# A change to a kernel

A Trainium2 kernel in raw Bass. Each change is traced through the code before it is run; then its result is given, and at the end why.

## The inputs

From the reference program:

~~~python
kernel_name = 'mk_seq_preln_d2_jaxref_r8_3e2ecb'
~~~

The reference program's inputs, by name, type and shape:

~~~text
L0_attn_inputs: float32 [4, 512, 128]
L0_attn_A: float32 [128]
L0_attn_BC: float32 [128, 128]
L0_ffn_wqkv: float32 [2, 128, 1536]
L0_ffn_q_scale: float32 [2, 64]
L0_ffn_k_scale: float32 [2, 64]
L0_ffn_wo: float32 [2, 512, 128]
L0_ffn_ln_g: float32 [2, 128]
L0_ffn_ln_b: float32 [2, 128]
L0_ffn_w1: float32 [2, 128, 682]
L0_ffn_b1: float32 [2, 682]
L0_ffn_w2: float32 [2, 341, 128]
L0_ffn_b2: float32 [2, 128]
L1_attn_Wq: float32 [128, 128]
L1_attn_bq: float32 [128]
L1_attn_Wk: float32 [128, 128]
L1_attn_bk: float32 [128]
L1_attn_Wv: float32 [128, 1024]
L1_attn_bv: float32 [1024]
L1_attn_gamma: float32 [128]
L1_attn_beta: float32 [128]
L1_ffn_gate_w: float32 [128, 32]
L1_ffn_shared_gate_w: float32 [128, 256]
L1_ffn_shared_up_w: float32 [128, 256]
L1_ffn_shared_down_w: float32 [256, 128]
L1_ffn_routed_gate_w: float32 [32, 128, 256]
L1_ffn_routed_up_w: float32 [32, 128, 256]
L1_ffn_routed_down_w: float32 [32, 256, 128]
~~~

## The kernel

This version passes the check below. Parts that the changes do not touch are left out, as marked.

~~~python
import concourse.bass as bass
from concourse import mybir
from contextlib import ExitStack
FP = mybir.dt.float32
BF = mybir.dt.bfloat16
I32 = mybir.dt.int32
U32 = mybir.dt.uint32
ALU = mybir.AluOpType
ACT = mybir.ActivationFunctionType
AX = mybir.AxisListType
P = 128
BATCH, SEQ = 4, 512
TOK = BATCH * SEQ
NT = SEQ // P
TILES = TOK // P
EPS = 1e-5
BANK = 512
LAYERS, HEADS, DH, WIN = 2, 8, 64, 64
INNER = HEADS * DH
HP = HEADS // 2
BLOCKS = LAYERS * BATCH
NTILES = NT * BLOCKS
HID, HC = 341, 3
HW = -(-HID // HC)
VW = DH + 1
H1, DK = 8, 16
GRP = 8
VG = P // GRP
PARTS = 6
RUNS = ((0, 0, 0, 3), (3, 0, 1, 2), (5, 0, 2, 1))
LEAD = 22
DRAIN_MAX = 8
KS = PARTS * DK
NSH = 3
EXP, INTER = 32, 256
IC = INTER // P
PER = 4
HALF = P // PER
# ... lines 39 to 45 stand in the diff
ROW = P + 1
NEG = -1e30
def head_at(j):
    return 2 * (j % HP) + j // HP
def build(nc, A, out):
    with ExitStack() as ctx:
        def sb(name, shape, dt=FP):
            return ctx.enter_context(nc.sbuf_tensor(name, shape, dt))
        def sem(name):
            return ctx.enter_context(nc.semaphore(name))
        region_w = sb("region_w", [P, EXP * EW + 88])
        region_a, region_d = region_w[:, 0:EXP * 2 * INTER], region_w[:, EXP * 2 * INTER:]
        region_b = sb("region_b", [P, 10400])
        region_r = sb("region_r", [P, 2 * 4096])
        sizes = {"region_a": EXP * 2 * INTER, "region_d": EXP * IC * P + 88, "region_b": 10400, "region_r": 2 * 4096}
        homes = {"region_a": region_a, "region_d": region_d, "region_b": region_b, "region_r": region_r}
        used = dict.fromkeys(sizes, 0)
        def part(region, width, dt=FP):
            name = next(n for n in homes if homes[n] is region)
            at = used[name]
            used[name] = at + width
            assert used[name] <= sizes[name], (name, used[name])
            return region[:, at:at + width]
        KZW = WIN + SEQ
        kT = [part(region_a, HP * KZW).rearrange("p (h t) -> p h t", h=HP) for _ in range(2)]
        v_al = [part(region_a, NT * HEADS * VW).rearrange("p (t h d) -> p t h d", t=NT, h=HEADS) for _ in range(2)]
# ... lines 72 to 78 stand in the diff
        hnT = part(region_a, SEQ)
        wqkv = [part(region_d, 3 * INNER) for _ in range(LAYERS)]
        wo = [part(region_d, 4 * P).rearrange("p (c n) -> p c n", c=4) for _ in range(LAYERS)]
        w1 = [part(region_d, 2 * HC * HW).rearrange("p (g c n) -> p g c n", g=2, c=HC) for _ in range(LAYERS)]
        w2 = [part(region_d, HC * P).rearrange("p (c n) -> p c n", c=HC) for _ in range(LAYERS)]
        tab_c, tab_s = (part(region_d, LAYERS * NT * 2 * DH).rearrange("p (l t z d) -> p l t z d", l=LAYERS, t=NT, z=2)
                        for _ in range(2))
        v_off = [part(region_b, NT * HEADS * VW).rearrange("p (t h d) -> p t h d", t=NT, h=HEADS) for _ in range(2)]
        sdiff = [part(region_b, HEADS * P).rearrange("p (h k) -> p h k", h=HEADS) for _ in range(2)]
        act = part(region_b, HC * SEQ)[0:HW].rearrange("p (c t) -> p c t", c=HC)
        qn = [part(region_b, 2 * INNER) for _ in range(2)]
        hs = part(region_b, SEQ).rearrange("p (t n) -> p t n", t=NT)
        rot = [part(region_r, 2 * INNER) for _ in range(2)]
        rotb = [part(region_r, 2 * INNER) for _ in range(2)]
        o_sb = [part(region_r, INNER) for _ in range(2)]
        ybase = part(region_r, SEQ).rearrange("p (t c) -> p t c", t=NT)
        y_late = [part(region_r, SEQ).rearrange("p (t c) -> p t c", t=NT) for _ in range(2)]
        xr = sb("xr", [P, TILES, P])
        y = [sb(f"y{s}", [P, NT, P]) for s in range(2)] + y_late
        hT = [sb(f"hT{s}", [P, SEQ]) for s in range(2)]
        pts = [sb(f"pts{i}", [P, HEADS, P]) for i in range(2)]
        rot_b = sb("rot_b", [P, 2 * INNER])
        hT_scan = [rot_b[:, s * SEQ:(s + 1) * SEQ] for s in range(2)]
        oT = [sb(f"oT{i}", [P, 4, P]) for i in range(2)]
        warm = sb("warm", [P, 1])
        ident = sb("ident", [P, P])
        ident_b = sb("ident_b", [P, P], BF)
        down_one = sb("down_one", [P, P])
        carry = sb("carry", [P, P])
        mask_b = sb("mask_b", [P, 2, P], BF)
        a_col = sb("a_col", [P, 1])
        bc_w = sb("bc_w", [P, P])
        ln_gb = sb("ln_gb", [P, LAYERS, 2])
        b1 = sb("b1", [HW, LAYERS, 2, HC])
        b2 = sb("b2", [P, LAYERS, P])
        stats = [sb(f"stats{i}", [P, NT, 6]) for i in range(2)]
        mv = [sb(f"mv{i}", [P, NT, 2]) for i in range(2)]
        rstd = [sb(f"rstd{i}", [P, NT]) for i in range(2)]
        ssum = sb("ssum", [P, 2 * HEADS])
        ssum_c = [sb(f"ssum_c{i}", [P, 2 * HEADS]) for i in range(2)]
        nbias = [sb(f"nbias{i}", [P, NT]) for i in range(2)]
        zero4 = sb("zero4", [P, NT])
        var_eps = [sb(f"var_eps{i}", [P, NT]) for i in range(2)]
        eps = sb("eps", [P, NT])
        neg_half = sb("neg_half", [P, 2 * HEADS])
        rnorm = sb("rnorm", [P, 2 * HEADS])
        smx = [sb(f"smx{i}", [P, HEADS]) for i in range(2)]
        orec = [sb(f"orec{i}", [P, 2, 4]) for i in range(2)]
        V1_AT = 28 * 2 * INTER
        def stack(region, at):
            return region[:, at:at + H1 * SEQ // 2].bitcast(BF).rearrange("p (h t) -> p h t", h=H1)
        half_st = H1 * SEQ // 2
# ... lines 131 to 137 left out
        z1, xn1 = y[0], [hT[0], region_r[:, 0:SEQ], hT[0], hT[0]]
        qk_late = [pts[0][:, i * 4:(i + 1) * 4, :].rearrange("p h q -> p (h q)") for i in range(2)]
        qk_f = [[rot_b[:, i * SEQ:(i + 1) * SEQ] for i in range(2)]] + [qk_late] * (BATCH - 1)
# ... lines 141 to 157 left out
        parts_dram = nc.dram_tensor("parts_dram", (2, 3, P, SEQ), BF).ap()
        wx = region_w[:, 0:EXP * EW].rearrange("p (e n) -> p e n", e=EXP)
        rows_m = region_b[:, half_st:half_st + TILES * ROW].rearrange("p (t c) -> p t c", t=TILES)
        h_m, row_id = rows_m[:, :, 0:P], rows_m[:, :, P:ROW].bitcast(U32)
# ... lines 162 to 171 left out
        rows_in = [pts[1][:, i, :] for i in range(AHEAD)]
# ... lines 173 to 176 left out
        ys = [region_r[:, 7424 + i * P:7424 + (i + 1) * P] for i in range(AHEAD)]
        warm2 = hT[1][:, 448:449]
        row_ids = region_r[:, 1536:1536 + PAIRS].bitcast(U32)
        rmax, rev2, esc, score, slot_f = (region_r[:, 1568 + i * TILES:1568 + (i + 1) * TILES] for i in range(5))
        slot_i = region_r[:, 1648:1664].bitcast(U32)
        exp_of = region_r[0:1, 1856:1856 + PER * PAIRS].bitcast(I32)
# ... lines 183 to 193 left out
        xs_dram = nc.dram_tensor("xs_dram", (SLOT_ROWS, ROW), FP).ap()
# ... lines 195 to 201 left out
        S = {n: sem(n) for n in (
# ... lines 203 to 207 left out
            "hnT_mm", "hnT_sb", "up_mm", "gelued", "acted", "down_mm", "y_out", "stored")}
        x_in = [sem(f"x_in{b}") for b in range(BATCH)]
        v_off_in = [sem(f"v_off_in{t}") for t in range(NT)]
        T = {n: sem("l1_" + n) for n in (
            "w_in", "wv_in", "wv", "q_bias", "vv", "ones_row", "zero", "ones", "xn_mm", "xn_sb", "qk_mm", "v_mm", "v_sb", "part", "rest", "parts", "stored",
# ... lines 213 to 215 left out
        M = {n: sem("moe_" + n) for n in (
            "zeros", "zeroed", "w_x", "w_in", "w_gate", "lg_used", "tri", "hT_mm", "hT_sb", "logits", "step", "rmax", "esc", "hot", "ranked",
            "row_mm", "rank_read", "slots", "counted", "scaled", "up_mm", "silu", "acted", "down_mm", "x4s", "scattered",
            "w_one", "w_two", "ids_in", "xT_mm", "xT_sb", "gu_mm", "r_silu", "r_act", "actT_mm", "actT_sb", "y_mm", "y_sb")}
        xs_in = [sem(f"moe_xs_in{i}") for i in range(AHEAD)]
        ys_out = [sem(f"moe_ys_out{i}") for i in range(AHEAD)]
        block = ctx.enter_context(nc.Block())
        def l1_steps():
# ... lines 224 to 249 left out
            yield from (("s_up", 0, 0), ("end", last, 0), ("silu", 0, 0), ("rstat", last, 0), ("scatter", 1, 0), ("scatter", 2, 0),
# ... lines 251 to 254 left out
                        ("s_up", 3, 0), ("silu", 3, 0), ("gate", 2, 1), ("add", 0, 0), ("add", 1, 0), ("row", 0, 0),
                        ("s_up", 3, 1), ("silu", 3, 1), ("gate", 3, 0), ("s_down", 2, 0), ("copies", 0, 0), ("gate", 3, 1),
                        ("s_down", 3, 0), ("copies", 1, 0), ("add", 2, 0), ("copies", 2, 0), ("add", 3, 0))
# ... lines 258 to 264 left out
        def layer_steps():
# ... lines 266 to 278 left out
            for i in range(NTILES):
# ... lines 280 to 312 left out
                if t == 3:
                    yield from of(BLOCKS, ("base", k))
# ... lines 315 to 347 left out
            yield from (("base", b), ("up", m - 3))
# ... lines 349 to 393 left out
        def turned(n, half):
# ... lines 395 to 397 left out
            return dst, src, tab_s[:, k // BATCH, t, :, half * 32:half * 32 + 32].unsqueeze(2).to_broadcast([P, 2, HEADS, 32])
# ... lines 399 to 401 left out
        def _(sp):
            def x_load(b):
                sp.dma_start(xr[:, b * NT:(b + 1) * NT, :], A["x"][b * SEQ:(b + 1) * SEQ, :].rearrange("(t p) c -> p t c", p=P))\
# ... lines 405 to 433 left out
                need(sp, v_off_in[t], 16 * (2 if t else 1) * k)
                if t:
                    sp.dma_start(v_off[p][0:WIN, t], v_al[p][WIN:P, t - 1]).then_inc(v_off_in[t], 16)
                sp.dma_start(v_off[p][WIN:P, t], v_al[p][0:WIN, t]).then_inc(v_off_in[t], 16)
            chunks = [2 * c for c in (5, 6, 7, 8, 11, 12, 13, 14, 15, 0, 3, 4, 1, 2, 10, 9)]
            def l1(what, b, i):
                g = 16 * b + i
                if what == "wv":
                    sp.wait_ge(S["rotated"], NTILES)
                    sp.dma_start(wv_raw, A["wv"]).then_inc(T["wv_in"], 16)
                    sp.dma_start(bv_raw, A["bv"].partition_broadcast(P)).then_inc(T["wv_in"], 16)
                if what == "probs" and g == 48:
                    sp.wait_ge(T["f_mm"], 48)
                    for dst, src in ((consts, A["consts"]), (tri_f, A["tri"]), (sg, A["sg"]), (su, A["su"]),
                                     (sd, A["sd"].rearrange("(c p) n -> p c n", p=P))):
                        sp.dma_start(dst, src).then_inc(M["w_in"], 16)
                if what == "probs" and i in (0, 3, 6, 13):
                    e0 = chunks.pop(0)
                    need(sp, T["ex"], g)
                    if e0 == 20:
                        sp.wait_ge(T["v_sb"], BATCH)
                    if e0 == 18:
                        sp.wait_ge(T["pv"], 8 * (BATCH - 1))
                    sp.dma_start(wx[:, e0:e0 + 2, :], A["wx"][:, e0:e0 + 2, :]).then_inc(M["w_x"], 16)
                if what == "split":
                    if b:
                        sp.wait_ge(st_in[b - 1], 16 * 2 * len(RUNS))
                    for z in range(2):
                        sp.wait_ge(T["parts"], 2 * b + z + 1)
                        sp.dma_start(parts_dram[z, :, :, :].rearrange("r p t -> p r t"), qk_parts[b][z]).then_inc(T["stored"], 16)
                if what == "load":
                    sp.wait_ge(T["stored"], 32 * (b + 1))
                    if b < 2:
                        sp.wait_ge(S["o_mm"], NTILES - (0 if b else NT))
                    if b == 2:
                        sp.wait_ge(T["v_mm"], b)
                    for row, at_q, at_k, n in RUNS:
                        for z, (st, at) in enumerate(((qst, at_q), (kst, at_k))):
                            sp.dma_start(st[b][row * DK:(row + n) * DK, :, :],
                                         parts_dram[z, at:at + n, :, :].rearrange("r (d h) t -> (r d) h t", h=H1))\
                              .then_inc(st_in[b], 16)
                if what == "shift":
                    sp.wait_ge(T["ms_sb"], b + 1)
                    for j in range(NSH):
                        sp.dma_start(qst[b][KS + j:KS + j + 1, :, :].rearrange("p h (q t) -> p (h q) t", q=NT),
                                     shift_p[:, j, :]).then_inc(sh_in[b], 16)
            for what, n in layer_steps():
                if what == "l1":
                    l1(*n)
                if what == "v":
# ... lines 484 to 492 stand in the diff
            for k in range(BATCH):
# ... lines 494 to 500 stand in the diff
            for r in range(AHEAD):
                sp.dma_start(rows_in[r], xs_dram[r * P:(r + 1) * P, 0:P]).then_inc(xs_in[r], 16)
            sp.dma_start(row_ids, xs_dram[:, P:ROW].bitcast(U32).rearrange("(j p) c -> p (j c)", p=P),
                         allow_slow_non_contiguous=True).then_inc(M["ids_in"], 16)
            for b in range(BATCH):
                sp.wait_ge(M["x4s"], b + 1)
                rows = out[b * SEQ:(b + 1) * SEQ, :].rearrange("(t p) c -> p t c", p=P)
                sp.dma_start(rows, xr[:, b * NT:(b + 1) * NT, :]).then_inc(S["stored"], 16)
            for j in range(PAIRS - AHEAD):
                sp.wait_ge(M["xT_mm"], j + 1)
                sp.dma_start(rows_in[j % AHEAD], xs_dram[(j + AHEAD) * P:(j + AHEAD + 1) * P, 0:P]).then_inc(xs_in[j % AHEAD], 16)
            for r in range(AHEAD):
                sp.wait_ge(ys_out[r], 16 * (PAIRS // AHEAD))
        @block.gpsimd
        def _(pool):
            g = nc.gpsimd
            g.memset(ident[:, :], 0.0).then_inc(S["idn"], 1)
            pool.wait_ge(S["idn"], 1)
            g.affine_select(out=ident[:, :], in_=ident[:, :], compare_op=ALU.not_equal, fill=1.0,
                            base=0, pattern=[[-1, P]], channel_multiplier=1).then_inc(S["idn"], 1)
            g.memset(eps[:, :], EPS).then_inc(S["idn"], 1)
            g.memset(neg_half[:, :], -0.5).then_inc(S["idn"], 1)
            pool.wait_ge(S["idn"], 4)
            def power(m):
                pool.wait_ge(S["ln_mv"], m + 1)
                g.tensor_tensor(var_eps[m % 2][:, :], mv[m % 2][:, :, 1], eps[:, 0:NT], ALU.add).then_inc(S["ln_eps"], 1)
                pool.wait_ge(S["ln_eps"], m + 1)
                g.tensor_tensor(rstd[m % 2][:, :], var_eps[m % 2][:, :], neg_half[:, 0:NT], ALU.pow)\
                 .then_inc(S["ln_rstd"], 1)
            def shift_of(m):
                i = by_act.index(m)
                pool.wait_ge(S["ln_rstd"], m + 1)
                if i == 0:
                    g.memset(zero4[:, :], 0.0).then_inc(S["ln_neg"], 1)
                    pool.wait_ge(S["ln_neg"], 1)
                g.tensor_tensor(nbias[m % 2][:, :], mv[m % 2][:, :, 0], rstd[m % 2][:, :], ALU.mult).then_inc(S["ln_neg"], 1)
                pool.wait_ge(S["ln_neg"], 2 * i + 2)
                g.tensor_tensor(nbias[m % 2][:, :], zero4[:, :], nbias[m % 2][:, :], ALU.subtract).then_inc(S["ln_neg"], 1)
            def constants():
                g.memset(down_one[:, :], 0.0).then_inc(S["idn"], 1)
                g.memset(carry[:, :], 0.0).then_inc(S["idn"], 1)
                pool.wait_ge(S["idn"], 6)
                g.affine_select(out=down_one[:, :], in_=down_one[:, :], compare_op=ALU.not_equal, fill=1.0,
                                base=1, pattern=[[-1, P]], channel_multiplier=1).then_inc(S["idn"], 1)
                g.affine_select(out=carry[:, :], in_=carry[:, :], compare_op=ALU.not_equal, fill=1.0,
                                base=1 - P, pattern=[[-1, P]], channel_multiplier=1).then_inc(S["idn"], 1)
                for p in range(2):
                    g.memset(kT[p][:, :, 0:WIN], 0.0).then_inc(S["zero_p"], 1)
                    g.memset(v_off[p][0:WIN, 0, :, :], 0.0).then_inc(S["zero_p"], 1)
# ... lines 550 to 556 stand in the diff
                g.tensor_tensor(rnorm[:, :], ssum_c[n % 2][:, :], neg_half[:, :], ALU.pow).then_inc(S["rnormed"], 1)
            def rotate(n):
                pool.wait_ge(S["normed"], n + 1)
                need(pool, S["rotated"], n - 1)
                for half in range(2):
                    dst, src, tab = turned(n, half)
                    g.tensor_tensor(dst, src, tab, ALU.mult).then_inc(S["rot_bb"], 1)
            def base(k):
                l, s = divmod(k, BATCH)
                pool.wait_ge(S["y_att"], k + 1)
                need(pool, S["y_out"], k)
                pool.wait_ge(S["par_in"], 3 * 16)
                bb = b2[:, l, :].unsqueeze(1).to_broadcast([P, NT, P])
                last = g.tensor_tensor(ybase[:, :, :], y[s][:, :, :], bb, ALU.add)
                if l == LAYERS - 1:
                    last.then_inc(S["based_y"], 1)
                    pool.wait_ge(S["based_y"], s + 1)
                    last = g.tensor_tensor(ybase[:, :, :], ybase[:, :, :], xr[:, s * NT:(s + 1) * NT, :], ALU.add)
                last.then_inc(S["based"], 1)
            def l1(what, b, i):
                if what == "stat":
                    n = ln_no["stat", b]
                    pool.wait_ge(S["ln_mv"], n + 1)
                    g.tensor_tensor(var_eps[n % 2][:, :], mv[n % 2][:, :, 1], eps[:, 0:NT], ALU.add).then_inc(T["vv"], 1)
                    pool.wait_ge(T["vv"], 2 * b + 1)
                    g.tensor_tensor(var_eps[n % 2][:, :], var_eps[n % 2][:, :], eps[:, 0:NT], ALU.mult).then_inc(T["vv"], 1)
                    pool.wait_ge(T["vv"], 2 * b + 2)
                    g.tensor_tensor(var_eps[n % 2][:, :], var_eps[n % 2][:, :], mv[n % 2][:, :, 1], ALU.add).then_inc(S["ln_eps"], 1)
                    pool.wait_ge(S["ln_eps"], n + 1)
                    g.tensor_tensor(rstd[n % 2][:, :], var_eps[n % 2][:, :], neg_half[:, 0:NT], ALU.pow).then_inc(S["ln_rstd"], 1)
                if what == "zero":
                    if b == 0:
                        pool.wait_ge(S["v_mm"], NTILES)
                        g.memset(ones_row, 1.0).then_inc(T["ones_row"], 1)
                        pool.wait_ge(S["o_mm"], NTILES)
                    if b == 1:
# ... lines 593 to 599 stand in the diff
                if what == "split":
                    for z in range(2):
                        pool.wait_ge(T["part"], 4 * b + z + 1)
                        g.tensor_tensor(qk_f[b][z], qk_f[b][z], part_of(b, z, 0), ALU.subtract).then_inc(T["rest"], 1)
                    for z in range(2):
                        pool.wait_ge(T["part"], 4 * b + z + 3)
                        g.tensor_tensor(part_of(b, z, 2), qk_f[b][z], part_of(b, z, 1), ALU.subtract).then_inc(T["parts"], 1)
# ... lines 607 to 613 stand in the diff
                        g.indirect_dma_start(out=xs_dram[:, :], out_offset=bass.IndirectOffsetOnAxis(ap=slot_i[:, t:t + 1], axis=0),
                                             in_=rows_m[:, t, :], in_offset=None).then_inc(M["scattered"], 16)
            for what, n in layer_steps():
                if what == "l1":
                    l1(*n)
                if what in ("fstat", "nstat"):
                    power(ln_no[what, n])
                    if ln_no[what, n] in by_act:
                        shift_of(ln_no[what, n])
                if (what, n) == ("fstat", 1):
                    constants()
                if what == "ff_rstd":
                    power(ln_no["ff_stats", n])
                if what == "ssq":
                    inverse_lengths(n)
                if what == "rot" and n >= DVE_TURNS:
                    rotate(n)
                if what == "base":
                    base(n)
            l1("zero", 2, 0)
# ... lines 634 to 645 stand in the diff
            act_ = nc.scalar.activation
            def load_table(function):
                need(a, S["warm"], loads[0])
                act_(warm[:, :], ones_f[:, 0:1], function).then_inc(S["warm"], 1)
                loads[0] += 1
            loads = [0]
            a.wait_ge(S["ones_f"], 1)
            load_table(ACT.Exp)
            def stream_low(k):
                a.wait_ge(S["yT_mm"], k + 1)
                need(a, S["v_mm"], NT * (k - 1))
                act_(hT[k % 2][0:64, :], ps[0:64, 2 * BANK:3 * BANK], ACT.Copy).then_inc(S["hT_lo"], 1)
            def norm_apply(m, b):
                i = by_act.index(m)
                a.wait_ge(S["ln_neg"], 2 * i + 3)
                for t in range(NT):
                    last = act_(y[b][:, t, :], xr[:, b * NT + t, :], ACT.Identity, scale=rstd[m % 2][:, t:t + 1],
                                bias=nbias[m % 2][:, t:t + 1])
                last.then_inc(S["ln_act"], 1)
            def squares(n):
                a.wait_ge(S["qk_mm"], n + 1)
                need(a, S["ssq"], n)
                act_(sq, bank(qk_bank(n), of=2), ACT.Square).then_inc(S["squared"], 1)
            def values_sb(n):
                k, t = divmod(n, NT)
                a.wait_ge(S["v_mm"], n + 1)
                need(a, S["o_mm"], n - 2 * NT + 1)
                if n == 0:
                    a.wait_ge(S["zero_p"], 6)
                if n >= 2 * NT:
                    a.wait_ge(v_off_in[t], 16 * (2 if t else 1) * (k - 1))
                act_(v_al[k % 2][:, t, :, 0:DH], bank(2).rearrange("p (h d) -> p h d", h=HEADS), ACT.Copy)\
                    .then_inc(S["v_sb"], 1)
            def heads_sb(n):
                k, t = divmod(n, NT)
                a.wait_ge(S["qkT_mm"], n + 1)
                need(a, S["s_mm"], n - 2 * NT + 2)
                act_(qT[k % 2][:, :, t * P:(t + 1) * P], bank(6).rearrange("p (h t) -> p h t", h=HP), ACT.Copy)\
                    .then_inc(S["qT_sb"], 1)
                act_(kT[k % 2][:, :, WIN + t * P:WIN + (t + 1) * P], bank(7).rearrange("p (h t) -> p h t", h=HP), ACT.Copy)\
                    .then_inc(S["kT_sb"], 1)
            def exponentials(n):
                need(a, S["o_mm"], n - 1)
                for z in range(2):
                    a.wait_ge(S["pT_mm"], 2 * n + z + 1)
                    act_(pts[n % 2][:, z * HP:(z + 1) * HP, :].rearrange("p h q -> p (h q)"), bank(6 + z), ACT.Exp)\
                        .then_inc(S["exped"], 1)
            def outputs_sb(n):
                a.wait_ge(S["oT_mm"], n + 1)
                need(a, S["wo_mm"], n - 1)
                act_(oT[n % 2].rearrange("p c t -> p (c t)"), bank(2), ACT.Copy).then_inc(S["oT_sb"], 1)
            def shifted_sb(k):
                a.wait_ge(S["hs_mm"], k + 1)
                need(a, S["hnT_mm"], k)
                act_(hs[:, :, 64:P], bank(2)[:, 0:SEQ // 2].rearrange("p (t c) -> p t c", t=NT), ACT.Copy)\
# ... lines 701 to 723 left out
            def l1(what, b, i):
# ... lines 725 to 733 left out
                if what == "qk":
                    if b == 1:
                        a.wait_ge(S["o_mm"], NTILES)
                    if b > 1:
                        a.wait_ge(T["parts"], 2 * b)
                        a.wait_ge(T["stored"], 32 * b)
# ... lines 740 to 752 left out
                if what == "probs":
                    a.wait_ge(T["f_mm"], 16 * b + i + 1)
                    if (b, i) == (0, 0):
                        a.wait_ge(S["y_out"], BLOCKS)
                        a.wait_ge(T["stored"], 32)
# ... lines 758 to 773 left out
                if what == "copies":
                    if b == 0:
                        a.wait_ge(M["slots"], 3)
                        a.wait_ge(M["w_x"], 16 * 16)
                    weights_two(b, expert_two(b))
                if what == "rpre":
                    a.wait_ge(M["hT_mm"], b + 1)
                    act_(hT_m[:, b * SEQ:(b + 1) * SEQ], bank(l1_bank[what, b, i]), ACT.Copy).then_inc(M["hT_sb"], 1)
# ... lines 782 to 833 left out
            for j in range(PAIRS):
                if j + 3 < PAIRS:
                    weights_two(j + 3, e)
                if j + 4 < PAIRS:
                    e = expert_two(j + 4)
                if j + 2 < PAIRS:
                    gate_sb(j + 2)
                if j + 3 < PAIRS:
                    tokens_sb(j + 3)
                if j + 1 < PAIRS:
                    back_sb(j + 1)
        @block.vector
        def _(v):
# ... lines 847 to 870 left out
            def scan(b):
# ... lines 872 to 874 left out
                d.tensor_tensor_scan(hT_scan[b % 2], a_col[:, 0:1].to_broadcast([P, SEQ]), bank(scan_bank(b)), 0.0,
                                     ALU.mult, ALU.add).then_inc(S["scanned"], 1)
            def recurrence_out(b):
                v.wait_ge(S["bc_mm"], b + 1)
                d.tensor_tensor(x_of(b), x_of(b), bank(out_bank(b)).rearrange("p (t c) -> p t c", t=NT),
                                ALU.add).then_inc(S["x1"], 1)
            def tables():
# ... lines 882 to 884 left out
                for l in range(LAYERS):
                    for z in range(2):
                        d.tensor_tensor(tab_c[:, l, :, z, :], base_c[:, :, z, :],
                                        scales[:, l, 0, z, :].unsqueeze(1).to_broadcast([P, NT, DH]), ALU.mult)
                        d.tensor_tensor(tab_s[:, l, :, z, :], base_s[:, :, z, :],
                                        scales[:, l, 1, z, :].unsqueeze(1).to_broadcast([P, NT, DH]), ALU.mult)
# ... lines 891 to 893 left out
            def stream_high(k):
                v.wait_ge(S["yT_mm"], k + 1)
                need(v, S["v_mm"], NT * (k - 1))
                d.tensor_copy(hT[k % 2][64:P, 1:SEQ], ps[64:P, 2 * BANK:3 * BANK - 1]).then_inc(S["hT_hi"], 1)
            def squares_sum(n):
                v.wait_ge(S["squared"], n + 1)
                need(v, S["ssq_c"], n)
                d.tensor_reduce(ssum[:, :], sq.rearrange("p (h d) -> p h d", d=DH), AX.X, ALU.add).then_inc(S["ssq"], 1)
# ... lines 902 to 904 left out
            def normalise(n):
                v.wait_ge(S["rnormed"], n + 1)
                need(v, S["rot_bb"], 2 * n - 2)
                d.tensor_tensor(qn[n % 2].rearrange("p (h d) -> p h d", d=DH),
                                bank(qk_bank(n), of=2).rearrange("p (h d) -> p h d", d=DH),
                                rnorm[:, :].unsqueeze(2).to_broadcast([P, 2 * HEADS, DH]), ALU.mult)\
                 .then_inc(S["normed"], 1)
            def scale_cos(n):
# ... lines 913 to 915 left out
                d.tensor_tensor(rot[n % 2].rearrange("p (z h d) -> p z h d", z=2, h=HEADS),
                                qn[n % 2].rearrange("p (z h d) -> p z h d", z=2, h=HEADS),
                                tab_c[:, k // BATCH, t, :, :].unsqueeze(2).to_broadcast([P, 2, HEADS, DH]), ALU.mult)\
                 .then_inc(S["rot_a"], 1)
            def rotate(n):
                v.wait_ge(S["rot_a"], n + 1)
                v.wait_ge(S["rot_bb"], 2 * n + 2)
                d.tensor_tensor(rot[n % 2], rot[n % 2], rotb[n % 2], ALU.add).then_inc(S["rotated"], 1)
            def scores_out(n):
# ... lines 925 to 929 left out
                d.tensor_tensor(sdiff[n % 2], sc, smx[n % 2][:, :].unsqueeze(2).to_broadcast([P, HEADS, P]),
                                ALU.subtract).then_inc(S["diffed"], 1)
            def o_out(n):
# ... lines 933 to 938 left out
                d.tensor_tensor(o_sb[n % 2].rearrange("p (b h d) -> p b h d", b=2, h=4), ob[:, :, :, 0:DH],
                                orec[n % 2][:, :, :].unsqueeze(3).to_broadcast([P, 2, 4, DH]), ALU.mult)\
                 .then_inc(S["o_norm"], 1)
            def y_att(k):
                ys = y[k % BATCH]
                v.wait_ge(S["wo_mm"], NT * (k + 1))
                d.tensor_tensor(ys[:, :, :], ys[:, :, :], bank(3).rearrange("p (t c) -> p t c", t=NT),
                                ALU.add).then_inc(S["y_att"], 1)
                v.wait_ge(S["y_att"], k + 1)
                need(v, S["hnT_mm"], k)
                d.tensor_copy(hs[:, :, 0:64], ys[:, :, 0:64]).then_inc(S["hs_lo"], 1)
            def gated_l0(m):
# ... lines 951 to 953 left out
                d.scalar_tensor_tensor(out=act[:, c, :], in0=ps[0:HW, up_bank(m) * BANK:(up_bank(m) + 1) * BANK],
                                       scalar=b1[:, l, 0, c:c + 1], in1=gel, op0=ALU.add,
                                       op1=ALU.mult).then_inc(S["acted"], 1)
            def y_out(k):
# ... lines 958 to 961 left out
                d.tensor_tensor(dst, ybase[:, :, :], bank(down_bank(k)).rearrange("p (t c) -> p t c", t=NT),
                                ALU.add).then_inc(S["y_out"], 1)
# ... lines 964 to 968 left out
            def choose(b, at):
# ... lines 970 to 980 left out
                d.tensor_tensor(te(m1[:, 0:n]), lg, top.unsqueeze(2).to_broadcast([P, NT, EXP]), ALU.is_equal)\
                 .then_inc(M["lg_used"], 1)
                v.wait_ge(M["lg_used"], b + 1)
                link(d.tensor_tensor(te(m2[:, 0:n]), te(m1[:, 0:n]),
                                     consts[:, 0:EXP].unsqueeze(1).to_broadcast([P, NT, EXP]), ALU.mult))
                link(d.tensor_reduce(rev2[:, tiles], te(m2[:, 0:n]), AX.X, ALU.max))
                d.tensor_tensor(hot[:, tiles, :], te(m2[:, 0:n]), rev2[:, tiles].unsqueeze(2).to_broadcast([P, NT, EXP]),
                                ALU.is_equal).then_inc(M["hot"], 1)
                v.wait_ge(M["hot"], b + 1)
            def scale_rows(b):
# ... lines 991 to 993 left out
                link(d.tensor_scalar(sc, esc[:, tiles], 1.0, None, ALU.add))
                link(d.reciprocal(sc, sc))
                v.wait_ge(M["hT_mm"], b + 1)
                d.tensor_copy(row_id[:, tiles, :], consts[:, P + b * NT:P + (b + 1) * NT].unsqueeze(2))
                d.tensor_tensor(h_m[:, tiles, :], h_m[:, tiles, :], sc.unsqueeze(2).to_broadcast([P, NT, P]), ALU.mult)\
                 .then_inc(M["scaled"], 1)
            def whole(dst):
                link(d.tensor_scalar(dst, dst, ROUNDER, None, ALU.add))
                link(d.tensor_scalar(dst, dst, -ROUNDER, None, ALU.add))
            def per_tile(dst, cnt):
                link(d.tensor_scalar(dst, cnt, (HALF - 1) / 2, 1.0 / HALF, ALU.add, ALU.mult))
            def te(x):
                return x.rearrange("p (t e) -> p t e", e=EXP)
            def each(x, n):
                return x.unsqueeze(1).to_broadcast([P, n, EXP])
            def slots_a(at):
# ... lines 1010 to 1013 left out
                link(d.tensor_tensor_scan(incl_a, ones_f[:, :], tiles_a, 0.0, ALU.mult, ALU.add))
# ... lines 1015 to 1019 left out
                link(d.tensor_tensor(te(m1[:, 0:n * EXP]), te(m1[:, 0:n * EXP]), each(first_a, n), ALU.add))
                link(d.tensor_tensor(te(m2[:, 0:n * EXP]), te(m1[:, 0:n * EXP]), hot[:, 0:n, :], ALU.mult))
                link(d.tensor_reduce(slot_f[:, 0:n], te(m2[:, 0:n * EXP]), AX.X, ALU.add))
                d.tensor_copy(slot_i[:, 0:n], slot_f[:, 0:n]).then_inc(M["slots"], 1)
# ... lines 1024 to 1026 left out
                link(d.tensor_reduce(count_a, at_most_a, AX.X, ALU.add))
                link(d.tensor_tensor(count_a, count_a, over_a, ALU.subtract))
            def slots_b(at):
# ... lines 1030 to 1034 left out
                link(d.tensor_tensor_scan(incl_b, ones_f[:, :], more_b, 0.0, ALU.mult, ALU.add))
                link(d.scalar_tensor_tensor(out=base_b, in0=incl_b, scalar=incl_a[:, EXP - 1:EXP], in1=more_b, op0=ALU.add,
# ... lines 1037 to 1039 left out
                d.tensor_tensor(part, rank_b, each(first_a, n), ALU.add).then_inc(M["rank_read"], 1)
                v.wait_ge(M["rank_read"], 2)
                link(d.tensor_tensor(over, over, each(shift_b, n), ALU.mult))
                link(d.tensor_tensor(part, part, over, ALU.add))
                link(d.tensor_tensor(part, part, hot[:, t0:TILES, :], ALU.mult))
                link(d.tensor_reduce(slot_f[:, t0:TILES], part, AX.X, ALU.add))
                d.tensor_copy(slot_i[:, t0:TILES], slot_f[:, t0:TILES]).then_inc(M["slots"], 1)
            def expert_list():
                link(d.tensor_scalar(at_most_b, incl_b, row_in_b, None, ALU.is_le))
                link(d.tensor_reduce(count_b, at_most_b, AX.X, ALU.add))
                d.tensor_tensor(count_b, count_b, count_a, ALU.add).then_inc(M["counted"], 1)
# ... lines 1051 to 1057 left out
            def add_s(b):
                v.wait_ge(M["down_mm"], b + 1)
                xb = xr[:, b * NT:(b + 1) * NT, :]
                d.tensor_tensor(xb, xb, bank(6 + b % 2).rearrange("p (t c) -> p t c", t=NT), ALU.add).then_inc(M["x4s"], 1)
# ... lines 1062 to 1068 left out
            def l1(what, b, i):
# ... lines 1070 to 1080 left out
                if what == "sums":
                    v.wait_ge(T["wv_in"], 32)
                    d.tensor_reduce(wvg, wv_raw.rearrange("p (c j) -> p c j", j=GRP), AX.X, ALU.add)
                    d.tensor_reduce(bvg, bv_raw.rearrange("p (c j) -> p c j", j=GRP), AX.X, ALU.add).then_inc(T["wv"], 1)
                if what == "val":
# ... lines 1086 to 1090 left out
                    d.tensor_tensor(v1[b % 3][:, :, :, 0:VG], bank(l1_bank[what, b, i]).rearrange("p (t h g) -> p t h g", t=NT, h=H1),
                                    bvg.rearrange("p (h g) -> p h g", h=H1).unsqueeze(1).to_broadcast([P, NT, H1, VG]),
                                    ALU.add).then_inc(T["v_sb"], 1)
# ... lines 1094 to 1112 left out
                if what == "end":
# ... lines 1114 to 1118 left out
                    d.tensor_tensor(att[:, :, :].rearrange("p t c -> p (t c)").rearrange("p (b j g) -> p b j g", b=2, j=16),
                                    o[:, :, :, 0:VG], arec[:, :, :].unsqueeze(3).to_broadcast([P, 2, 16, VG]), ALU.mult)\
# ... lines 1121 to 1123 left out
                    d.tensor_tensor(xb, xb, att[:, :, :], ALU.add).then_inc(T["x3"], 1)
# ... lines 1125 to 1134 left out
                if what == "add":
# ... lines 1136 to 1141 left out
                if what == "copies":
                    if b == 0:
                        v.wait_ge(M["slots"], 3)
                        v.wait_ge(M["w_x"], 16 * 16)
                    weights_one(b, [expert_of(b, w) for w in (1, 2)])
                if what == "row":
                    v.wait_ge(M["row_mm"], 1)
                    at = l1_bank[what, b, i] * BANK
                    d.tensor_scalar(exp_of, ps[0:1, at:at + PER * PAIRS], float(EXP - 1), None, ALU.min).then_inc(M["slots"], 1)
# ... lines 1151 to 1214 left out
            def routed_sb(j):
                v.wait_ge(M["y_mm"], j + 1)
                if j >= AHEAD:
                    v.wait_ge(ys_out[j % AHEAD], 16 * (j // AHEAD))
                d.tensor_copy(ys[j % AHEAD], bank(6 + j % 2)[:, 0:P]).then_inc(M["y_sb"], 1)
# ... lines 1220 to 1222 left out
            for j in range(PAIRS):
                if j + 3 < PAIRS:
                    weights_one(j + 3, pair)
                if j + 4 < PAIRS:
                    pair = [expert_of(j + 4, 1)]
                if j + 2 < PAIRS:
                    gated(j + 2)
                if j + 4 < PAIRS:
# ... lines 1231 to 1233 left out
        def _(pe):
# ... lines 1235 to 1294 left out
            def masks(n):
# ... lines 1296 to 1299 left out
                for w in range(2):
                    for par in range(2):
                        rows = slice(DH * par, DH * (par + 1))
                        mm(bank(4 + par)[w * WIN:(w + 1) * WIN, :].rearrange("p (h k) -> p h k", h=HP), ident_b[rows, rows],
                           mask_b[rows, 1 if t + w == 0 else 0, :].unsqueeze(1).to_broadcast([WIN, HP, P]),
# ... lines 1305 to 1359 left out
            def shifted(k):
                ys = y[k % BATCH]
# ... lines 1362 to 1365 left out
                dst = bank(2)[:, 0:SEQ // 2].rearrange("p (t c) -> p t c", t=NT)
                mm(dst, down_one[:, :], ys[:, :, 64:P], start=True, stop=False, skip_group_check=True)
                mm(dst[:, 1:NT, :], carry[:, :], ys[:, 0:NT - 1, 64:P], start=False, stop=True,
# ... lines 1369 to 1411 left out
            def shared_up(n, n0):
                c, b = n % IC, n // IC
                for z, w in enumerate((sg, su)):
                    last = mm(bank(n0 + z), w[:, c * P:(c + 1) * P], hT_m[:, b * SEQ:(b + 1) * SEQ], start=True, stop=True)
                last.then_inc(M["up_mm"], 1)
            def rank_a(n0):
# ... lines 1418 to 1420 left out
                for t in range(n - 1):
                    mm(rows[:, t + 1:, :], ones_b, hot[:, t, :].unsqueeze(1).to_broadcast([P, n - 1 - t, EXP]), start=False,
# ... lines 1423 to 1426 left out
            def rank_b(n0):
                n = TILES - NT
                rows, cnt = bank(n0, NT * EXP).rearrange("p (t e) -> p t e", e=EXP), bank(n0 + 1, EXP)
                for t in range(n):
                    mm(cnt, ones_b, hot[:, t, :], start=(t == 0), stop=False, skip_group_check=True)
                    mm(rows, ones_b, hot[:, t, :].unsqueeze(1).to_broadcast([P, NT, EXP]), start=(t == 0), stop=False,
# ... lines 1433 to 1436 left out
                for t in range(n, TILES - 1):
                    mm(rows[:, t - n + 1:, :], ones_b, hot[:, t, :].unsqueeze(1).to_broadcast([P, TILES - 1 - t, EXP]), start=False,
# ... lines 1439 to 1449 left out
            def l1(what, b, i):
# ... lines 1451 to 1459 left out
                if what == "row":
                    n0 = l1_banks(what, b, i, (M["slots"], 3), 1)
                    pe.wait_ge(M["counted"], 1)
                    mm(ps[0:1, n0 * BANK:n0 * BANK + PER * PAIRS], count_b[0:PER * PAIRS, :], ident[0:PER * PAIRS, 0:PER * PAIRS],
# ... lines 1464 to 1516 left out
                if what == "route":
# ... lines 1518 to 1520 left out
                    for t in range(NT):
                        c0 = b * SEQ + t * P
# ... lines 1523 to 1574 left out
            def tokens_T(j):
                pe.wait_ge(xs_in[j % AHEAD], 16 * (j // AHEAD + 1))
                tr(bank(j % 2)[:, 0:P], rows_in[j % AHEAD], ident[:, :]).then_inc(M["xT_mm"], 1)
# ... lines 1578 to 1606 left out
            pe.wait_ge(M["slots"], 3)
# ... lines 1608 to 1617 left out
            for j in range(PAIRS):
                if j + 2 < PAIRS:
                    gate_up(j + 2)
                if j + 3 < PAIRS:
                    first[j + 3] = first_of(j + 3)
                    tokens_T(j + 3)
                if j + 1 < PAIRS:
                    gated_T(j + 1)
                down(j)
def rotary_tables(np):
    f = np.float32
    half = np.arange(0, DH, 2, dtype=f)
    inv = (f(1.0) / np.power(f(10000.0), half / f(DH))).astype(f)
    t = np.arange(SEQ, dtype=f)
    fr = t[:, None] * inv[None, :]
    fr = np.concatenate([fr, fr], -1)
    base = (half + f(0.4 * DH)) / f(1.4 * DH)
    power = (t - SEQ // 2) / f(WIN // 2)
    sc = np.power(base[None, :], power[:, None]).astype(f)
# ... lines 1637 to 1641 left out
    def lay(x):
        return np.ascontiguousarray(x.reshape(NT, P, 2, DH).transpose(1, 0, 2, 3).astype(f))
    return lay(c), lay(s)
def routing_constants(np):
    row = np.concatenate([EXP - np.arange(EXP), np.arange(P - EXP)])
    ids = P * np.arange(TILES)[None, :] + np.arange(P)[:, None]
    return np.concatenate([np.broadcast_to(row, (P, P)), ids], 1).astype(np.float32)
def selector(np):
    sel = np.zeros((P, 2, 2, VG + 1), np.float32)
# ... lines 1651 to 1654 left out
    return sel.reshape(P, 2, 2 * (VG + 1))
def arrays_of(np, i):
    def c(a):
        return np.ascontiguousarray(a)
    def by_dim(a):
        a = np.asarray(a)
        return c(a.reshape(a.shape[:-1] + (H1, DK)).swapaxes(-1, -2).reshape(a.shape))
    tab_c, tab_s = rotary_tables(np)
    q = np.arange(P)[:, None] % WIN
    k = np.arange(P)[None, :]
    inside = (q <= k) & (k <= q + WIN)
    first = inside & ~(k < WIN)
    f = np.float32
    mask = np.stack([np.where(inside, f(0), f(NEG)), np.where(first, f(0), f(NEG))], 1)
    qs, ks = np.asarray(i["L0_ffn_q_scale"]), np.asarray(i["L0_ffn_k_scale"])
    def swap(a):
        return np.concatenate([a[:, DH // 2:], a[:, :DH // 2]], -1)
    scales = np.stack([np.stack([qs, ks], 1), np.stack([swap(qs), swap(ks)], 1)], 1)
    w1, b1, w2 = (np.asarray(i["L0_ffn_" + n]) for n in ("w1", "b1", "w2"))
    w1 = np.pad(w1.reshape(LAYERS, P, 2, HID), ((0, 0),) * 3 + ((0, HC * HW - HID),)).reshape(LAYERS, P, 2, HC, HW)
    b1 = np.pad(b1.reshape(LAYERS, 2, HID), ((0, 0),) * 2 + ((0, HC * HW - HID),)).reshape(LAYERS, 2, HC, HW)
    w2 = np.pad(w2, ((0, 0), (0, HC * HW - HID), (0, 0))).reshape(LAYERS, HC, HW, P)
    return {
        "x": c(np.asarray(i["L0_attn_inputs"]).reshape(TOK, P)),
        "a": c(np.asarray(i["L0_attn_A"]).reshape(P, 1)),
        "bc": c(i["L0_attn_BC"]),
        "tab_c": tab_c, "tab_s": tab_s, "mask": c(mask.astype(f)),
        "scales": c(scales.reshape(LAYERS, 2, 2, DH)),
        "wqkv": c(i["L0_ffn_wqkv"]), "wo": c(i["L0_ffn_wo"]), "w1": c(w1), "w2": c(w2),
        "b1": c(b1.transpose(3, 0, 1, 2)), "b2": c(i["L0_ffn_b2"]),
        "wq": by_dim(i["L1_attn_Wq"]), "wk": by_dim(i["L1_attn_Wk"]), "wv": c(i["L1_attn_Wv"]), "bv": c(i["L1_attn_bv"]),
        "bqk": c(np.stack([by_dim(i["L1_attn_bq"]), by_dim(i["L1_attn_bk"])], 1)),
        "gb1": c(np.stack([np.asarray(i["L1_attn_gamma"]), np.asarray(i["L1_attn_beta"])], 1)),
        "sel": selector(np),
        "sg": c(i["L1_ffn_shared_gate_w"]), "su": c(i["L1_ffn_shared_up_w"]), "sd": c(i["L1_ffn_shared_down_w"]),
        "gate": c(i["L1_ffn_gate_w"]),
        "wx": c(np.concatenate([np.asarray(i["L1_ffn_routed_gate_w"]).transpose(1, 0, 2),
                                np.asarray(i["L1_ffn_routed_up_w"]).transpose(1, 0, 2),
                                np.asarray(i["L1_ffn_routed_down_w"]).reshape(EXP, IC, P, P).transpose(2, 0, 1, 3)
                                .reshape(P, EXP, IC * P)], -1)),
        "consts": routing_constants(np),
        "tri": c(np.triu(np.ones((P, P), np.float32), 1)),
        "ln_gb": c(np.stack([np.asarray(i["L0_ffn_ln_g"]), np.asarray(i["L0_ffn_ln_b"])], 1).transpose(2, 0, 1)),
    }
def kernel(**inputs):
    import numpy as _np
    import concourse.bacc as _bacc
    from concourse import mybir as _mybir
    from concourse.bass_utils import run_bass_kernel_spmd as _run
    nc = _bacc.Bacc("TRN2", target_bir_lowering=False, num_devices=1)
# ... lines 1705 to 1711 stand in the diff
~~~

## The check

Each version is built for the chip and then run in the instruction-level simulator with its race detector on. The run must end, and the outputs must be finite and agree with the reference within bounds. A version can fail by a data race, a semaphore race, a deadlock, NaN or inf, wrong values, a read of memory that it has not written, or a refusal by the build. The simulator fills memory that was never written with NaN and refuses most reads of bytes that still belong to an earlier tile.

## Change 1, to the kernel above

~~~diff
--- before.py
+++ after.py
@@ -39,7 +39,6 @@
 SLOTS = TOK // HALF + EXP - 1
 PAIRS = -(-SLOTS // PER)
 EW = 2 * INTER + IC * P
-SKIP = 1e30
 ROUNDER = 2.0 ** 23
 AHEAD, WBUF = 4, 5
 SLOT_ROWS = PAIRS * P
@@ -72,7 +71,7 @@
         qT = [part(region_a, HP * SEQ).rearrange("p (h t) -> p h t", h=HP) for _ in range(2)]
         sq = part(region_a, 2 * INNER)
         gel = part(region_a, SEQ)[0:HW]
-        ZEROS = 4 * ROW
+        ZEROS = P + PAIRS
         zeros = part(region_a, ZEROS)
         used["region_a"] = EXP * 2 * INTER - SEQ - 4 * P
         wq, wk, wvg, bvg = (part(region_a, P) for _ in range(4))
@@ -484,9 +483,11 @@
                     shift_values(n)
                 if (what, n) == ("v", 3):
                     sp.wait_ge(M["zeros"], 2)
-                    n_z = SLOT_ROWS // P * ROW // ZEROS
-                    sp.dma_start(xs_dram.rearrange("(p r) c -> p (r c)", p=P).rearrange("p (n z) -> p n z", z=ZEROS),
-                                 zeros.unsqueeze(1).to_broadcast([P, n_z, ZEROS])).then_inc(M["zeroed"], 16)
+                    slots = xs_dram.rearrange("(j p) c -> p j c", p=P)
+                    blank = zeros[:, 0:P].unsqueeze(1).to_broadcast([P, PAIRS, P])
+                    sp.dma_start(slots[:, :, 0:P], blank).then_inc(M["zeroed"], 16)
+                    sp.dma_start(slots[:, :, P:ROW], zeros[:, P:ZEROS].unsqueeze(2), allow_slow_non_contiguous=True)                        .then_inc(M["zeroed"], 16)
+                    sp.dma_start(out[TOK:, :].rearrange("(j p) c -> p j c", p=P), blank).then_inc(S["stored"], 16)
             sp.wait_ge(S["y_out"], BLOCKS)
             sp.wait_ge(T["ones_row"], 1)
             sp.wait_ge(T["wv"], 1)
@@ -494,7 +495,7 @@
                 rows = kst[k][KS:KS + NSH, :, :].rearrange("p h (n t) -> p (h n) t", t=P)
                 sp.dma_start(rows, ones_row.unsqueeze(1).to_broadcast([NSH, H1 * NT, P])).then_inc(T["ones"], 16)
             sp.dma_start(gate_w, A["gate"]).then_inc(M["w_gate"], 16)
-            sp.wait_ge(M["zeroed"], 16)
+            sp.wait_ge(M["zeroed"], 2 * 16)
             for what, b, i in l1_steps():
                 l1(what, b, i)
             sp.wait_ge(M["scattered"], 16 * TILES)
@@ -550,7 +551,7 @@
                     g.memset(v_al[p][:, :, :, DH:VW], 1.0).then_inc(S["zero_p"], 1)
                 g.memset(zeros, 0.0).then_inc(M["zeros"], 1)
                 pool.wait_ge(M["zeros"], 1)
-                g.memset(zeros.rearrange("p (n c) -> p n c", c=ROW)[:, :, P:ROW], SKIP).then_inc(M["zeros"], 1)
+                g.iota(zeros[:, P:ZEROS].bitcast(I32), pattern=[[P, PAIRS]], base=TOK, channel_multiplier=1).then_inc(M["zeros"], 1)
             def inverse_lengths(n):
                 pool.wait_ge(S["ssq_c"], n + 1)
                 need(pool, S["normed"], n)
@@ -593,7 +594,7 @@
                         pool.wait_ge(T["part"], 4)
                     if b == 2:
                         pool.wait_ge(S["y_out"], BLOCKS)
-                        pool.wait_ge(M["zeroed"], 16)
+                        pool.wait_ge(M["zeroed"], 2 * 16)
                     g.memset(z_pad(v1[b]), 0.0).then_inc(T["zero"], 1)
                     pool.wait_ge(T["zero"], 2 * b + 1)
                     g.memset(v1[b][:, :, :, VG:VG + 1], 1.0).then_inc(T["zero"], 1)
@@ -607,7 +608,7 @@
                 if what == "rstat":
                     power(ln_no["rstat", b])
                 if what == "scatter":
-                    pool.wait_ge(M["zeroed"], 16)
+                    pool.wait_ge(M["zeroed"], 2 * 16)
                     pool.wait_ge(M["slots"], 2 if b == BATCH - 1 else 1)
                     pool.wait_ge(M["scaled"], b + 1)
                     for t in range(b * NT, (b + 1) * NT):
@@ -634,12 +635,11 @@
             for what, b, i in l1_steps():
                 l1(what, b, i)
             pool.wait_ge(M["ids_in"], 16)
-            pool.wait_ge(S["stored"], 16 * BATCH)
+            pool.wait_ge(S["stored"], 16 * (BATCH + 1))
             for j in range(PAIRS):
                 pool.wait_ge(M["y_sb"], j + 1)
                 g.indirect_dma_start(out=out[:, :], out_offset=bass.IndirectOffsetOnAxis(ap=row_ids[:, j:j + 1], axis=0),
-                                     in_=ys[j % AHEAD], in_offset=None, bounds_check=TOK - 1, oob_is_err=False,
-                                     compute_op=ALU.add)\
+                                     in_=ys[j % AHEAD], in_offset=None, compute_op=ALU.add)\
                  .then_inc(ys_out[j % AHEAD], 16)
         @block.scalar
         def _(a):
@@ -1705,7 +1705,7 @@
     arrays = arrays_of(_np, inputs)
     args = {n: nc.dram_tensor(f"in_{n}", a.shape, _mybir.dt.from_np(a.dtype), kind="ExternalInput").ap()
             for n, a in arrays.items()}
-    out = nc.dram_tensor("out_0", (TOK, P), _mybir.dt.float32, kind="ExternalOutput").ap()
+    out = nc.dram_tensor("out_0", (TOK + SLOT_ROWS, P), _mybir.dt.float32, kind="ExternalOutput").ap()
     build(nc, args, out)
     r = _run(nc, [{f"in_{n}": a for n, a in arrays.items()}], core_ids=[0])
-    return r.results[0]["out_0"].reshape(BATCH, SEQ, P)
+    return r.results[0]["out_0"][0:TOK].reshape(BATCH, SEQ, P)
~~~

### Trace

1. The hunks, in order.
   - H1: `SKIP` goes.
   - H2: `ZEROS` goes from `4 * ROW` to `P + PAIRS`, which resizes the `zeros` tile in `region_a`.
   - H3: one fill DMA of `xs_dram` becomes two (payload, id column) on `M["zeroed"]`. A third DMA fills `out[TOK:]` from `zeros` on `S["stored"]`.
   - H4, H6, H7: waits on `M["zeroed"]` go from 16 to 32, on SP, on pool "zero" b == 2 and on pool "scatter".
   - H5: the memset of `SKIP` becomes an `iota` into `zeros[:, P:ZEROS]`.
   - H8: the pool wait on `S["stored"]` goes from 64 to 80. The final indirect DMA loses `bounds_check` and `oob_is_err`.
   - H9: `out_0` grows by `SLOT_ROWS` rows, and the host slices `[0:TOK]`.

2. Constants. HALF = 128 // 4 = 32, and SLOTS = 2048 // 32 + 31 = 95. PAIRS = ceil(95 / 4) = 24, SLOT_ROWS = 3072 and ROW = 129. ZEROS was 516 and is now 152. EW = 512 + 256 = 768. `SKIP` had one printed user, the removed memset.

3. Placement of `zeros` in `region_a`.
   - `kT` takes 2 * 4 * 576 = 4608, and `v_al` 2 * 4 * 8 * 65 = 4160, giving 8768.
   - `qT` takes 4096 (12864), `sq` 1024 (13888) and `gel` 512 (14400).
   - `zeros` is therefore columns 14400 to 14552. The next group is pinned at 16384 - 512 - 512 = 15360, so nothing moves, and the tile shrank. Space closes.

4. The iota. `g.memset(zeros, 0.0)` increments `M["zeros"]` to 1, pool waits for 1, and then the iota increments it to 2. SP waits for 2 before the DMAs. That wait is needed, because the DMAs read what Pool wrote, and it orders both writers before them. The target is SBUF, 24 int32 columns, and iota belongs to GpSimd. The value at (p, j) is 2048 + p + 128j: 2048 at (0, 0), 3583 at (127, 11), and 5119 at (127, 23).

5. Shapes of the fills.
   - `slots = xs_dram.rearrange("(j p) c -> p j c", p=P)` is [128, 24, 129]. `slots[:, :, 0:P]` is [128, 24, 128], as is `blank`.
   - The id column is [128, 24, 1] on both sides, and the bits are copied FP to FP. Columns 0:128 and 128:129 together cover every slot row.
   - `out[TOK:, :]` has 3072 rows and gives [128, 24, 128].
   - Each DMA has 3072 runs over 16 engines, far below 65,535 per engine. Partitions come from dim 0, and a source may repeat. Legal.

6. Are the ids in range and unique without the bounds check? Slot row s = 128j + p holds 2048 + s, so an unused slot points at its own row in `out`. Used slots are overwritten by the scatter with token ids below 2048. The maximum, 5119, is below 5120. Within one final DMA the dummy rows are distinct. A token row occurs once, as `slot_i[:, t:t + 1]` gives one slot per token. The accumulate hazard for repeated indices does not arise.

7. What is added to a dummy row? The payload is zero, and the routed path has no printed bias, so a finite value is added to a row that the fill set to zero. The host discards those rows. `(TOK + SLOT_ROWS, P)[0:TOK]` reshapes to (4, 512, 128). No NaN and no wrong value comes from here.

8. Semaphore counts. `M["zeroed"]` gets 16 + 16 = 32, and every printed wait asks for the full 32, so mixed partial completions cannot satisfy it early. `S["stored"]` gets 16 from the tail fill and 4 * 16 from the block stores, 80 in all. Pool waits for 80 before the first accumulate. The accumulates are therefore ordered behind the tail fill and the stores of rows 0:2048. The fill needs only `M["zeros"]`, so there is no cycle.

9. Scatter against fill on `xs_dram`: `pool.wait_ge(M["zeroed"], 2 * 16)` stands before the indirect DMAs, so both column groups have landed. The SP reads wait for `M["scattered"]` at 16 * TILES. Ordered.

10. The source side: who overwrites `zeros` while a fill may still read it? There are now three readers. Two increment `M["zeroed"]`. The third, `sp.dma_start(out[TOK:, :]..., blank).then_inc(S["stored"], 16)`, does not. The only printed wait on `S["stored"]` is the pool's final wait for 80.

11. Later writers of columns 14400 to 14552.
    - `wx` is `region_w[:, 0:EXP * EW]` in rows of 768. The chunk with e0 = 18 covers 18 * 768 = 13824 to 20 * 768 = 15360, which contains the whole `zeros` tile. `chunks` ends in 9, so this is the sixteenth load, at b = 3, i = 13. Its waits are `need(sp, T["ex"], g)`, `T["pv"]` at 24 and the earlier `M["zeroed"]` at 32.
    - V1_AT = 28 * 512 = 14336 lies just below `zeros`. The pool's b == 2 branch waits for `M["zeroed"]` before `g.memset(z_pad(v1[b]), 0.0)`, which fits an overlap with `zeros`. The lines that place `v1` are left out, so this writer supports the point without proving it.

12. Does `M["zeroed"]` at 32 cover the third read? No. The third DMA is issued after the two that produce the 32, so that count says nothing about it. Do later SP DMAs cover it through queue order? The Trainium skill on DMA says completion is not FIFO per issuing engine, and that the ordering an author has is the completion semaphore. One SDMA engine's queue does finish an earlier descriptor's read before a later descriptor completes, but the pool memset is an engine write and has no such tie except through some later DMA that is waited on. For the `wx` load the start of its write is not held behind the end of the earlier read either.

13. Could another awaited event stand in? `S["y_out"]`, `T["ex"]` and `T["pv"]` come from compute. None of their printed producers consumes the tail fill or waits for `S["stored"]`. In real time the fill, about 1.5 MiB issued at step ("v", 3), ends long before either overwrite, so values would come out right. A race detector works on order, and no printed order exists.

14. Weighing. Ids, shapes, counts, the size of `out` and the accumulates hold. The fault is the read of `zeros` by the `out[TOK:]` fill against the reuse of the same bytes by the `wx` load of experts 18 and 19, and very likely by the memset of `v1[2]` before it. The reuse waits cover only `M["zeroed"]`. The expected failure is a data race in SBUF. The remaining doubt is whether the detector credits later DMAs on the same queue with finishing this one.

Verdict before the run: it fails with a data race (chance of passing: 27 in 100).

### Result

The version passed the check. It also gave the right result on a Trainium2 chip.

## Why change 1 passed

A near version failed with a data race:

~~~text
RaceCondition: Single-core race (core 0)
READ(out_0) without proper synchronization with prior op WRITE(out_0) that updates moe_ys_out0 to 16, but this READ only waited on moe_ys_out0 >= 0. Both are SDMA packets (numbered per (queue, engine) ring, over the whole run, in the order their producers registered them): prior is packet #16 on SWDGE queue 0 (qPoolDynamic) engine 13; current is packet #18 on SWDGE queue 0 (qPoolDynamic) engine 13: same ring (engine 13), but no packet from #16 up to (not including) #18 carries DMB, and a bit on the later packet itself orders nothing before it. Remedy: DMB on the earlier packet (or one between  [cut]
[cut]
~~~

From that version to this one (the hunks that bear on the fault; 3 others are left out):

~~~diff
--- before.py
+++ after.py
@@ -72,5 +72,5 @@
         sq = part(region_a, 2 * INNER)
         gel = part(region_a, SEQ)[0:HW]
-        ZEROS = ROW
+        ZEROS = P + PAIRS
         zeros = part(region_a, ZEROS)
         used["region_a"] = EXP * 2 * INTER - SEQ - 4 * P
@@ -484,7 +484,9 @@
                 if (what, n) == ("v", 3):
                     sp.wait_ge(M["zeros"], 2)
-                    sp.dma_start(xs_dram.rearrange("(j p) c -> p j c", p=P),
-                                 zeros.unsqueeze(1).to_broadcast([P, PAIRS, ROW])).then_inc(M["zeroed"], 16)
-                    sp.dma_start(out[TOK:TOK + P, :], zeros[:, 0:P]).then_inc(S["stored"], 16)
+                    slots = xs_dram.rearrange("(j p) c -> p j c", p=P)
+                    blank = zeros[:, 0:P].unsqueeze(1).to_broadcast([P, PAIRS, P])
+                    sp.dma_start(slots[:, :, 0:P], blank).then_inc(M["zeroed"], 16)
+                    sp.dma_start(slots[:, :, P:ROW], zeros[:, P:ZEROS].unsqueeze(2), allow_slow_non_contiguous=True)                        .then_inc(M["zeroed"], 16)
+                    sp.dma_start(out[TOK:, :].rearrange("(j p) c -> p j c", p=P), blank).then_inc(S["stored"], 16)
             sp.wait_ge(S["y_out"], BLOCKS)
             sp.wait_ge(T["ones_row"], 1)
@@ -550,5 +552,5 @@
                 g.memset(zeros, 0.0).then_inc(M["zeros"], 1)
                 pool.wait_ge(M["zeros"], 1)
-                g.iota(zeros[:, P:ROW].bitcast(I32), pattern=[[0, 1]], base=TOK, channel_multiplier=1).then_inc(M["zeros"], 1)
+                g.iota(zeros[:, P:ZEROS].bitcast(I32), pattern=[[P, PAIRS]], base=TOK, channel_multiplier=1).then_inc(M["zeros"], 1)
             def inverse_lengths(n):
                 pool.wait_ge(S["ssq_c"], n + 1)
@@ -1704,5 +1706,5 @@
     args = {n: nc.dram_tensor(f"in_{n}", a.shape, _mybir.dt.from_np(a.dtype), kind="ExternalInput").ap()
             for n, a in arrays.items()}
-    out = nc.dram_tensor("out_0", (TOK + P, P), _mybir.dt.float32, kind="ExternalOutput").ap()
+    out = nc.dram_tensor("out_0", (TOK + SLOT_ROWS, P), _mybir.dt.float32, kind="ExternalOutput").ap()
     build(nc, args, out)
     r = _run(nc, [{f"in_{n}": a for n, a in arrays.items()}], core_ids=[0])
~~~

The riskiest place is the final loop. `ys_out[j % AHEAD]` is not waited on by the pool queue, so up to four indirect adds with `compute_op=ALU.add` can be in flight, and nothing orders their read-modify-writes of `out`. They are safe only if no two touch one row. The deciding rule, from the Trainium skill's DMA page, is that an accumulating DMA must wait for any other access of the same bytes.

`g.iota(..., pattern=[[P, PAIRS]], base=TOK, channel_multiplier=1)` with the separate id-column fill gives slot row 128j + p the id 2048 + 128j + p. The ids run from 2048 to 5119 inside the 5120 rows of `out`. They differ across all 24 DMAs, and each token holds one slot.

The near version used `pattern=[[0, 1]]` and 128 spare rows. Every unused slot of partition p then pointed at 2048 + p, whatever j was. Its message names a read of `out_0` after a write that raises `moe_ys_out0` to 16, with a wait of only >= 0 and no DMB between packets #16 and #18 on one ring. The prior is the j = 0 add. The current is likely a following add, perhaps j = 2, meeting the same spare row.

The trace in hindsight. The forecast was wrong. Steps 10 to 14 found that the third fill's read of `zeros` is not counted in `M["zeroed"]`, which is true, but took that for a race. Step 12 named the way out, "some later DMA that is waited on", and did not look for it; step 13 then dismissed `S["y_out"]`. The printed code has the chain. The `v_off` copies follow on the same SP queue, 64 partitions each, so 16 engines. `values_sb` waits on `v_off_in[t]` from n = 8 on; the waits from n = 12 on ask for the copies of block 1 and later, which are issued after the fill. Its output feeds the blocks counted by `S["y_out"]`. The DMA page says a later descriptor's completion guarantees that an earlier one on that engine's queue has finished reading. Both the pool memset and the SP loads wait for `S["y_out"]` at `BLOCKS`. Step 11 left that wait out for both writers, so the statements in step 12 about the `wx` load, in step 13 that no printed order exists, and in step 14 that the reuse waits cover only `M["zeroed"]` are false. The passing version therefore lacks this fault.

Step 6 computed the ids correctly but stated the distinctness of the dummy rows only "Within one final DMA". The pairs of adds in flight, which decide the case, were never tested, though its own formula settles them.

To carry over. When accumulating indirect DMAs overlap without waits, check that destination rows, dummy rows included, are distinct across all of them, not only within one. When a DMA's source is reused, look for a later waited DMA on the same queue and engines, since its completion shows that the earlier reads have finished.
